# A change to a kernel

A Trainium2 kernel in raw Bass. Each change is traced through the code before it is run; then its result is given, and at the end why.

## The inputs

From the reference program:

~~~python
kernel_name = 'mk_hybrid_d2_jaxref_r8_bd36d2'
~~~

The reference program's inputs, by name, type and shape:

~~~text
L0_attn_a_hidden_states: float32 [16, 256, 128]
L0_attn_a_Wq: float32 [1024, 128]
L0_attn_a_bq: float32 [1024]
L0_attn_a_Wk: float32 [1024, 128]
L0_attn_a_bk: float32 [1024]
L0_attn_a_Wv: float32 [1024, 128]
L0_attn_a_bv: float32 [1024]
L0_attn_a_Wo: float32 [128, 1024]
L0_attn_a_bo: float32 [128]
L0_attn_b_w_qkv: float32 [128, 384]
L0_attn_b_w_out: float32 [128, 128]
L0_ffn_w_gate: int32 [384, 128]
L0_ffn_w_up: int32 [384, 128]
L0_ffn_w_down: int32 [128, 384]
L1_attn_a_w_attn: float32 [384, 128]
L1_attn_a_w_proj: float32 [128, 128]
L1_attn_b_Wq: float32 [128, 128]
L1_attn_b_bq: float32 [128]
L1_attn_b_Wk: float32 [128, 128]
L1_attn_b_bk: float32 [128]
L1_attn_b_Wv: float32 [128, 128]
L1_attn_b_bv: float32 [128]
L1_attn_b_Wo: float32 [128, 128]
L1_attn_b_bo: float32 [128]
L1_attn_b_U: float32 [8, 8]
L1_attn_b_V: float32 [8, 8]
L1_ffn_w_gate: float32 [352, 128]
L1_ffn_w_up: float32 [352, 128]
L1_ffn_w_down: float32 [128, 352]
~~~

## The kernel

This version passes the check below. Parts that the changes do not touch are left out, as marked.

~~~python
from contextlib import ExitStack
import concourse.bass as bass
import numpy as np
from concourse import mybir
F32 = mybir.dt.float32
F32R = mybir.dt.float32r
BF16 = mybir.dt.bfloat16
I32 = mybir.dt.int32
ACT = mybir.ActivationFunctionType
ALU = mybir.AluOpType
AX = mybir.AxisListType
P = 128
SEQS, TOK, DIM = 16, 256, 128
TILES = TOK // P
BATCH = SEQS
RING = 2
FIRST = 2
HEADS = 16
BIG_D = 64
BIG = HEADS * BIG_D
CHUNKS = BIG // P
SD = DIM // HEADS
CHUNK = 64
# ... lines 24 to 27 left out
HID0, HID1 = 384, 352
H0C = HID0 // P
H1C = [P, P, HID1 - 2 * P]
# ... lines 31 to 37 left out
AHEAD = {"band": None, "causal": "ffn0", "chunk": "ffn0", "lowrank": "ffn1", "end": "ffn1"}
ATTENTIONS = ("band", "causal", "chunk", "lowrank")
SMALL = ("causal", "chunk", "lowrank")
CONSTANT = ("band", "lowrank")
UNITS = [(kind, b) for kind in (*ATTENTIONS, "end") for b in range(BATCH)]
SCORE_FILLS = {"band": 6, "causal": 6, "chunk": 2, "lowrank": 8}
# ... lines 44 to 49 stand in the diff
def forward_steps(kind):
    return norm_steps(AHEAD[kind]) + [("ffn", 1), ("hid", 1), ("ffn", 2), ("hid", 2)]
def finish_steps(kind):
    steps = [*(("quant", i) for i in range(len(QUANT_OPS))), ("ffn", 3)] if AHEAD[kind] == "ffn1" else []
    return steps + [("down",), ("res",)]
# ... lines 55 to 81 left out
def work(kind, step):
    name, i = step[0], step[-1] if len(step) > 1 else 0
    big, low, fp4 = kind == "band", kind == "lowrank", AHEAD[kind] == "ffn1"
    first = step[-1] == 0
    narrow = name == "S" and kind in ("band", "causal") and not first
    return {
# ... lines 88 to 97 left out
        "down": [("pe", 1.34)],
        "res": [("dve", 0.34), ("sp", 0.5)] if kind == "end" else [("dve", 1.35), ("pool", 0.85)],
        "qk": [("pe", 1.43), ("dve", 1.56), ("pool", 1.21)] if big else [("pe", 0.72 if low else 1.43)],
# ... lines 101 to 106 stand in the diff
        "score": [("pe", {"band": 0.78, "causal": 0.56 if i > 1 else 0.77, "chunk": 0.3, "lowrank": 0.24}.get(kind)), ("dve", 1.13)],
        "parts": [("pool", 1.0)],
        "nm": [("pe", 0.12), ("act", 0.28)],
        "S": [("pe", {"band": 0.99 if narrow else 1.74, "causal": 0.55 if narrow else 0.8, "chunk": 0.52, "lowrank": 0.48}.get(kind)),
# ... lines 111 to 118 left out
        "out": [("pe", 3.7 if big else 0.5), ("dve", 1.35), ("pool", 0.85)],
    }[name]
def needs(u, step, eng):
# ... lines 122 to 127 stand in the diff
            yield u, ("low", True), "dve"
        if step == ("ffn", 3):
            yield u, ("quant", 2), "pool"
        if name == "down":
            yield (u, ("ffn", 3), "act") if AHEAD[kind] == "ffn1" else (u, ("hid", 2), "dve")
# ... lines 133 to 235 left out
    if eng == "sp" and name == "stack":
        yield u, ("cast", 1), "pool"
        if u == BATCH:
            yield u, ("zero",), "pool"
        if u >= BATCH + RING:
            yield u - RING, LAST_S[UNITS[u - RING][0]], "pe"
# ... lines 242 to 248 stand in the diff
WAKE = {"pe": 0.05, "act": 0.03, "dve": 0.03, "pool": 0.07, "sp": 0.1}
LEAD = {
    "pe": {
        "tail": {"band": -1.574, "causal": 26.104, "chunk": 10.753, "lowrank": -0.884},
        "finish": {"causal": -2.336, "chunk": -0.206, "lowrank": -0.262, "end": -0.693},
# ... lines 254 to 281 left out
def released_by(u, step):
    name, small = step[0], UNITS[u][0] != "band"
# ... lines 284 to 290 left out
def queued():
    stages = {stage: [] for stage in STAGES}
    for u, (kind, _) in enumerate(UNITS):
        if kind != "band":
            stages["forward"] += [(u, step) for step in forward_steps(kind)]
            stages["finish"] += [(u, step) for step in finish_steps(kind)]
# ... lines 297 to 302 stand in the diff
    for stage, steps in stages.items():
        for u, step in steps:
            before_this = None
            for eng, time in work(UNITS[u][0], step):
                waits = [*needs(u, step, eng)] + [before_this] * (before_this is not None)
                queues[stage, eng].append((u, step, time, waits))
                before_this = (u, step, eng)
    earlier = {(u, step, eng): waits + [(*q[i - 1][:2], eng)] * (i > 0)
               for (_, eng), q in queues.items() for i, (u, step, _, waits) in enumerate(q)}
# ... lines 312 to 325 left out
def make_plan():
# ... lines 327 to 329 left out
    order, slots = {eng: [] for eng in ENGINES}, {}
    held = [[] for _ in range(SLOTS)]
    left = sum(len(q) for q in queues.values())
    while left:
        known = [(done[of[-1]] if of else 0.0, s) for s, of in enumerate(held) if not of or of[-1] in done]
        slot_at, slot = min(known) if known else (None, None)
# ... lines 336 to 358 left out
        (stage, eng), (u, step, time, _) = key, queues[key][heads[key]]
# ... lines 360 to 369 left out
ORDER, SLOT, MODEL_END = make_plan()
# ... lines 371 to 377 left out
FRONT_NO = numbered("pe", "front", lambda u, step: step[0] in FRONT_FILLS)
# ... lines 379 to 386 left out
def build(nc, a, out):
    ctx = ExitStack()
    with ctx:
        def sb(name, shape, dt=F32):
            return ctx.enter_context(nc.sbuf_tensor(name, shape, dt))
# ... lines 392 to 394 left out
        def sem(name, kept=False):
            s = ctx.enter_context(nc.semaphore(name))
            if not kept:
                loop_sems.append(s)
            return s
        ident = sb("ident", [P, P])
# ... lines 401 to 409 left out
                "chunk": sb("rope_chunk", [P, 2, TOK])}
        bias_qk = sb("bias_qk", [P, CHUNKS, 4])
        band_qk = [sb(f"band_qk{i}", [P, CHUNKS, 4, P], F32R) for i in range(2)]
        band_v = [sb(f"band_v{i}", [P, BIG], F32R) for i in range(2)]
        band_o = sb("band_o", [P, CHUNKS, DIM])
        small_qkv = {n: [sb(f"{n}_qkv{i}", [P, 5, P], F32R) for i in range(2)] for n in SMALL}
        small_o = {n: sb(f"{n}_o", [P, DIM]) for n in SMALL}
        low_bias = sb("low_bias", [P, 3])
        const_row = [sb(f"const_row{i}", [1, DIM]) for i in range(2)]
        const = {n: sb(f"const_{n}", [P, DIM]) for n in CONSTANT}
        int_gu = sb("int_gu", [P, H0C, 2, P], F32R)
        int_d = sb("int_d", [P, H0C, DIM])
        fp4_gu = [sb(f"fp4_gu{i}", [P, 2, HID1], F32R) for i in range(2)]
        fp4_d = sb("fp4_d", [P, 3, DIM])
        x = sb("x", [P, BATCH, TILES, DIM])
        stats6 = sb("stats6", [P, TILES, 6])
# ... lines 426 to 431 stand in the diff
        band_r = sb("band_r", [P, RING, CHUNKS, 2, TOK])
        band_rb = sb("band_rb", [P, CHUNKS, 2, TOK], BF16)
        band_va = sb("band_va", [P, RING, TILES, HEADS, BIG_D])
        parts = sb("parts", [P, 3, 2, TOK], BF16)
# ... lines 436 to 450 left out
        small_d = sb("small_d", [P, 2, TOK])
        ctxT = sb("ctxT", [P, CHUNKS, TOK])
        va_flat = band_va[:, 0].rearrange("p t h d -> p (t h d)")
# ... lines 454 to 462 left out
        at = 2 * half_r + TILES * HID1
# ... lines 464 to 467 left out
        NW = 6 * P + HID1
        rb_flat = band_rb[:].rearrange("p j q n -> p (j q n)").bitcast(F32)
        xq = rb_flat[:, 2 * NQ + 2 * NQ // BLOCK:2 * NQ + 2 * NQ // BLOCK + TOK].rearrange("p (t c) -> p t c", t=TILES)
        def quant_buffers(flat, n):
# ... lines 472 to 484 stand in the diff
        rstd_ready = sem("rstd_ready")
        xn_ready = sem("xn_ready")
        const_added = sem("const_added")
        front_full = sem("front_full")
        back_full = sem("back_full")
        slot_free = [sem(f"slot_free{i}") for i in range(SLOTS)]
        xh_ready = sem("xh_ready")
# ... lines 492 to 497 stand in the diff
        rest1 = sem("rest1")
        cast2 = sem("cast2")
# ... lines 500 to 516 left out
        dve_link = sem("dve_link")
        loads = [sem(f"load{i}", kept=True) for i in range(len(a["loads"]))]
        set_act = sem("set_act", kept=True)
# ... lines 520 to 525 stand in the diff
            def by_block(v):
                return v.rearrange("p (b e) -> p b e", e=BLOCK)
            def spread(v):
                return v.unsqueeze(2).to_broadcast([P, blocks, BLOCK])
            ops = (
                lambda: v.tensor_reduce(amax, by_block(src), axis=AX.X, op=ALU.max, apply_absolute_value=True),
                lambda: v.tensor_scalar(amax, amax, 1.0 / 6.0, 1e-12 / keep, ALU.mult, ALU.max),
                lambda: v.reciprocal(rs, amax),
                lambda: v.tensor_tensor(by_block(qx), by_block(src), spread(rs), ALU.mult),
                lambda: v.tensor_scalar(qp.bitcast(I32), qx.bitcast(I32), 0x7F800000, None, ALU.bitwise_and),
                lambda: v.tensor_scalar(qp, qp, 1.0, 1.5 * 2.0 ** 22, ALU.max, ALU.mult),
                lambda at, blocks: v.tensor_tensor(qx[:, at], qx[:, at], qp[:, at], ALU.add),
                lambda at, blocks: v.tensor_tensor(qx[:, at], qx[:, at], qp[:, at], ALU.subtract),
                lambda at, blocks: v.tensor_tensor(by_block(dst[:, at]), by_block(qx[:, at]),
                                                   amax[:, blocks].unsqueeze(2).to_broadcast([P, blocks.stop - blocks.start, BLOCK]), ALU.mult))
            for i in which:
                if i < 6:
                    last = ops[i]()
                    link(last)
                    continue
                for k in range(pieces):
                    part = slice(k * blocks // pieces, (k + 1) * blocks // pieces)
                    last = ops[i](slice(part.start * BLOCK, part.stop * BLOCK), part)
                    if i < len(ops) - 1 or k < pieces - 1:
                        link(last)
            return last
        staged = [0]
# ... lines 553 to 565 stand in the diff
        st_intd = probs_i[:, H0C * 2 * P:H0C * 3 * P]
        st_lb, st_bv = ctxT[:, 0, 0:3], ctxT[:, 1, 0:CHUNKS]
        st_bo = ctxT[0:1, 2, :].rearrange("p (a b) -> p a b", a=2)
# ... lines 569 to 601 stand in the diff
                nc.gpsimd.memset(minus_half[:], -0.5)
# ... lines 603 to 608 stand in the diff
            def _(dve):
                linked = [0]
                def link(ins):
                    linked[0] += 1
                    ins.then_inc(dve_link, 1)
                    dve.wait_ge(dve_link, linked[0])
# ... lines 615 to 641 stand in the diff
                link(split(low, st_lowf))
                link(nc.vector.tensor_copy(small_o["lowrank"][:], slots[:, 0, 512:512 + P]))
                nc.vector.tensor_copy(low_bias[:], slots[:, 0, 704:707]).then_inc(set_dve, 1)
                loaded(dve, "bo")
                dve.wait_ge(set_pe, 2)
# ... lines 647 to 662 stand in the diff
                    return nc.tensor.matmul(o, lhsT, rhs, start=start, stop=stop)
                loaded(pe, "low", "diag", "low_bias", "ident", "band_o", "bv")
                for i, d in enumerate((0, 0, 1)):
                    mm(slots[:, 0, i * P:(i + 1) * P], st_low[:, i, :], st_diag[:, d, :])
                    mm(slots[:, 0, 704 + i:705 + i], st_diag[:, d, :], st_lb[:, i:i + 1])
# ... lines 668 to 685 stand in the diff
        first_sem, last_sem = loop_sems[0].num, loop_sems[-1].num
        assert last_sem - first_sem + 1 == len(loop_sems)
        def clear_semaphores():
# ... lines 689 to 699 left out
        qbase = [before(u, {kind: 1 for kind in AHEAD if AHEAD[kind] == "ffn1"}) for u in range(n_units + 1)]
        def last_exp(u):
            return BACK_NO[u, LAST_S[UNITS[u][0]]]
        def slot(u, step):
            return slots[:, SLOT[u, step][0], :]
        def free_sem(u, step):
            return slot_free[SLOT[u, step][0]]
        def released(eng, u, step):
            eng.wait_ge(slot_free[SLOT[u, step][0]], SLOT[u, step][1] + 1)
# ... lines 709 to 716 left out
            if kind == "lowrank":
                return i // 4, 4 * (i % 4), 4, TOK
            return (0, 8 * i, 8, P) if i < 2 else (1, 4 * (i - 2), 4, TOK)
# ... lines 720 to 727 stand in the diff
                        sp.wait_ge(x_final, b + 1)
                        sp.dma_start(out[b].rearrange("(t p) c -> p t c", p=P), x[:, b]).then_inc(stored, 16)
                    if step != ("stack",):
                        return
                    s = sbase[u]
                    sp.wait_ge(split_done, s + 1)
                    if s:
                        sp.wait_ge(stack_loaded, 64 * s)
                    for part, t, n in ((0, 0, 3), (1, 3, 2), (2, 5, 1)):
                        sp.dma_start(scratch[0, t:t + n].rearrange("t p n -> p t n"),
                                     parts[:, part:part + 1, 0, :].to_broadcast([P, n, TOK])).then_inc(scratch_written, 16)
                    for t, n in ((0, 3), (3, 2), (5, 1)):
                        sp.dma_start(scratch[1, t:t + n].rearrange("t p n -> p t n"),
                                     parts[:, 0:n, 1, :]).then_inc(scratch_written, 16)
                    sp.wait_ge(scratch_written, WRITES * (s + 1))
                    sp.wait_ge(back_full, last_exp(max(u - RING, BATCH - RING) if s < RING else u - RING) + 1)
                    sp.wait_ge(stack_zeroed, 1)
                    for qk in range(2):
                        rows = scratch[qk].rearrange("t (d h) n -> (t d) h n", h=HEADS)
                        for half in range(2):
                            sp.dma_start(stack[qk][64 * half:64 * half + KROWS, b % RING],
                                         rows[:, half::2, :]).then_inc(stack_loaded, 16)
                walk("sp", front_half, None)
                sp.wait_ge(stored, 16 * BATCH)
            @block.gpsimd
            def _(pool):
# ... lines 754 to 759 left out
                def link(ins):
                    linked[0] += 1
                    ins.then_inc(pool_link, 1)
                    pool.wait_ge(pool_link, linked[0])
                def norm(u, ahead):
                    b = UNITS[u][1]
                    xn = xn_ffn if ahead else xn_attn
                    if ahead and u == BATCH:
                        pool.wait_ge(pv_done, gbase[BATCH - RING + 1])
                    elif ahead and qbase[u]:
                        pool.wait_ge(xq_scaled, qbase[u])
                    elif u > BATCH * ahead:
                        pool.wait_ge(front_full, FRONT_NO[u - 1, ("xT", ahead)] + 1)
                    pool.wait_ge(rstd_ready, RSTD_NO[u, ahead] + 1)
                    for t in range(TILES):
                        nc.gpsimd.tensor_scalar(xn[:, t, :], x[:, b, t, :], mean_var[:, b, t, 0:1],
                                                rstd[:, b, t:t + 1], ALU.subtract, ALU.mult).then_inc(xn_ready, 1)
                def negated_maxima(u):
# ... lines 778 to 784 left out
                    src, rest = nmx[:, u % 2], nmx_d[:]
# ... lines 786 to 789 left out
                    nc.gpsimd.tensor_tensor(p3, twice(rest), p2, ALU.subtract).then_inc(nm_ready, 1)
                def clear_values():
                    pool.wait_ge(pv_done, gbase[BATCH])
                    link(nc.gpsimd.memset(small_va, 0.0))
                    nc.gpsimd.memset(small_va[:, :, :, :, SD:SD + 1].rearrange("p b t h d -> p (b t h) d"), 1.0).then_inc(values_clear, 1)
                def front_half(u, step):
# ... lines 796 to 802 left out
                    if step == ("rope",) and kind != "lowrank":
                        pool.wait_ge(rope_ready, 2 * (sbase[u] + 1))
                        nc.gpsimd.tensor_tensor(small_r, small_r, small_d[:], ALU.add).then_inc(rot_ready, 1)
# ... lines 806 to 811 left out
                    if step == ("zero",):
                        pool.wait_ge(back_full, last_exp(BATCH - RING) + 1)
                        nc.gpsimd.memset(band_flat[:, 0:2 * half_r], 0.0).then_inc(stack_zeroed, 1)
                    if step == ("xq", 1):
                        pool.wait_ge(xq_scaled, qbase[u] + 1)
# ... lines 817 to 826 left out
                    if kind == "band" and step[0] == "qk":
# ... lines 828 to 832 left out
                        part = rope_part[:, n % 2]
# ... lines 834 to 848 left out
            def _(act):
# ... lines 850 to 855 left out
                def ffn(u, i):
                    kind = AHEAD[UNITS[u][0]]
                    n, F = FRONT_NO[u, ("ffn", i)], slot(u, ("ffn", i))
# ... lines 859 to 867 left out
                    else:
                        act.wait_ge(front_full, n + 1)
                        F = F.rearrange("p (t c) -> p t c", t=TILES)
# ... lines 871 to 874 left out
                             F[0:H1C[2], :, 2 * P:3 * P]).then_inc(free_sem(u, ("ffn", i)), 1)
# ... lines 876 to 949 left out
            def _(dve):
                linked = [0]
                def link(ins):
                    linked[0] += 1
                    ins.then_inc(dve_link, 1)
                    dve.wait_ge(dve_link, linked[0])
# ... lines 956 to 968 left out
                def low_part(u, ahead):
                    hi, lo = xT_ffn if ahead else xT_attn
                    dve.wait_ge(xh_ready, LOW_NO[u, ahead] + 1)
                    nc.vector.tensor_tensor(lo[:], slot(u, ("xT", ahead))[:, 0:TOK], hi[:], ALU.subtract).then_inc(free_sem(u, ("xT", ahead)), 1)
                def ffn(u, i):
                    kind = AHEAD[UNITS[u][0]]
                    F = slot(u, ("ffn", i))
# ... lines 976 to 984 left out
                    if kind == "ffn0":
                        w = 2 if i == 1 else 1
                        F = F[:, 0:512 * w].rearrange("p (w g c) -> p w g c", w=w, g=2)
# ... lines 988 to 994 left out
                    nc.vector.tensor_tensor(h_out, g_out, up, ALU.mult).then_inc(free_sem(u, ("ffn", i)), 1)
                def quantise_hidden(u, i):
                    if i == 0:
                        released(dve, u, ("ffn", 1))
                        released(dve, u, ("ffn", 2))
                        if qbase[u]:
                            dve.wait_ge(hq_ready, qbase[u])
# ... lines 1002 to 1004 left out
                def down(u):
                    n, b = FRONT_NO[u, ("down",)], UNITS[u][1]
                    dve.wait_ge(front_full, n + 1)
                    xb = x[:, b].rearrange("p t c -> p (t c)")
                    scale = 0.5 / 127.0 ** 3 if AHEAD[UNITS[u][0]] == "ffn0" else 0.5
                    nc.vector.scalar_tensor_tensor(xb, slot(u, ("down",))[:, 0:TOK], scale, xb, ALU.mult, ALU.add).then_inc(free_sem(u, ("down",)), 1)
# ... lines 1011 to 1017 left out
                def maxima(u, step):
# ... lines 1019 to 1021 left out
                    dve.wait_ge(front_full, FRONT_NO[u, step] + 1)
                    src = slot(u, step).rearrange("p (a j w) -> p a j w", a=2, w=width)
                    dst = nmx[:, u % 2, t, h:h + heads].rearrange("p (j a) -> p a j", a=2)
                    nc.vector.tensor_reduce(dst, src, axis=AX.X, op=ALU.max, negate=True).then_inc(free_sem(u, step), 1)
                def three_parts(out3, src, rest, done):
# ... lines 1027 to 1032 left out
                    nc.vector.tensor_tensor(p3, twice(rest), p2, ALU.subtract).then_inc(done, 1)
                def front_half(u, step):
# ... lines 1035 to 1044 left out
                    if name == "st":
                        if b == 0:
                            dve.wait_ge(x0_loaded, 16 * FIRST)
                        if b == FIRST:
                            dve.wait_ge(x_loaded, 16 * (BATCH - FIRST))
# ... lines 1050 to 1052 left out
                    if kind == "band" and name == "qk":
# ... lines 1054 to 1057 left out
                        dve.wait_ge(front_full, n + 1)
# ... lines 1059 to 1066 left out
                        dve.sem_inc(free_sem(u, step), 1)
                    if name == "rope":
                        n = FRONT_NO[u, ("qk", 0)]
                        dve.wait_ge(front_full, n + 1)
                        if sbase[u]:
                            dve.wait_ge(split_done, sbase[u])
                        F = slot(u, ("qk", 0)).rearrange("p (qk rot c) -> p rot qk c", qk=2, rot=2)
                        if kind == "lowrank":
                            link(nc.vector.tensor_scalar(small_r[:, 0], F[:, 0, 0], low_bias[:, 0:1], None, ALU.add))
                            link(nc.vector.tensor_scalar(small_r[:, 1], F[:, 0, 1], low_bias[:, 1:2], None, ALU.add))
                            dve.sem_inc(free_sem(u, ("qk", 0)), 1)
                            dve.sem_inc(rot_ready, 1)
                        else:
                            for i, products in enumerate((small_r, small_d[:])):
                                nc.vector.tensor_tensor(products, F[:, i], twice(rope[kind][:, i]), ALU.mult).then_inc(rope_ready, 1)
                            dve.wait_ge(rope_ready, 2 * (sbase[u] + 1))
# ... lines 1083 to 1088 stand in the diff
                    if name == "den":
                        n = BACK_NO[u, step]
                        dve.wait_ge(back_full, n + 1)
                        den = slot(u, step)[:, 0:TOK].rearrange("p (t j r) -> p t j r", t=TILES, j=4)[:, :, :, 0:GROUPS]
                        nc.vector.reciprocal(rden[:].rearrange("p t (g j) -> p t j g", g=GROUPS), den).then_inc(free_sem(u, step), 1)
                        released(dve, u, step)
                        three_parts(rd3, rden[:], nmx_r[:], rden_ready)
                    if name == "scale":
                        n, g = BACK_NO[u, step], step[1]
                        dve.wait_ge(back_full, n + 1)
                        part = ctxT[:, 2 * g:2 * g + 2, :]
                        nc.vector.tensor_tensor(part, slot(u, step).rearrange("p (c n) -> p c n", c=2)[:, :, 0:TOK], part, ALU.mult).then_inc(free_sem(u, step), 1)
                    if name == "ctx":
# ... lines 1102 to 1105 left out
                        nc.vector.tensor_tensor(ctxn[:, t, :].rearrange("p (h d) -> p h d", d=SD), view[:, :, 0:SD],
                                                rden[:, t, :].unsqueeze(2).to_broadcast([P, HEADS, SD]), ALU.mult).then_inc(free_sem(u, step), 1)
                    if name == "out":
# ... lines 1109 to 1113 left out
                        nc.vector.tensor_tensor(xb, slot(u, step)[:, 0:TOK], xb, ALU.add).then_inc(free_sem(u, step), 1)
# ... lines 1115 to 1118 left out
            def _(pe):
                def mm(o, lhsT, rhs, start=True, stop=True, shared=False):
                    return nc.tensor.matmul(o, lhsT, rhs, start=start, stop=stop, skip_group_check=shared)
# ... lines 1122 to 1129 left out
                def take(u, step):
                    at, filled = SLOT[u, step]
                    if filled:
                        pe.wait_ge(slot_free[at], filled)
                    return slots[:, at, :]
# ... lines 1135 to 1140 left out
                def transposed_norm(u, ahead):
                    F = take(u, ("xT", ahead))
                    if ahead and AHEAD[UNITS[u][0]] == "ffn1":
                        pe.wait_ge(xq_ready, qbase[u] + 1)
                    else:
                        pe.wait_ge(xn_ready, 2 * (XN_NO[u, ahead] + 1))
                    src = xq if ahead and AHEAD[UNITS[u][0]] == "ffn1" else xn_ffn if ahead else xn_attn
                    for t in range(TILES):
                        last = nc.tensor.transpose(F[:, t * P:(t + 1) * P], src[:, t, :], ident[:])
                    last.then_inc(front_full, 1)
                def ffn(u, i):
                    kind = AHEAD[UNITS[u][0]]
                    if i < 3:
                        F = take(u, ("ffn", i))
                        released(pe, u, ("xT", True))
                        if kind == "ffn0":
                            for j in ((0, 1) if i == 1 else (2,)):
                                for g in range(2):
                                    o = F[:, (j % 2) * 512 + g * TOK:(j % 2) * 512 + (g + 1) * TOK]
# ... lines 1160 to 1165 stand in the diff
                    else:
                        F = take(u, ("ffn", 3))
                        pe.wait_ge(hq_ready, qbase[u] + 1)
# ... lines 1169 to 1171 left out
                        last.then_inc(front_full, 1)
                def down(u):
                    kind = AHEAD[UNITS[u][0]]
                    F = take(u, ("down",))
# ... lines 1176 to 1183 left out
                    for t in range(TILES):
                        for j, n in enumerate(rows):
                            last = mm(F[:, t * P:(t + 1) * P], hid[0:n, j, t * P:(t + 1) * P], w[0:n, j, :], j == 0, j == 2)
                    last.then_inc(front_full, 1)
                def front_half(u, step):
                    kind, b = UNITS[u]
# ... lines 1190 to 1195 stand in the diff
                        transposed_norm(u, step[1])
                    if name == "score":
                        row_scores(u, step)
                    if name in ("qk", "v"):
                        F = take(u, step)
# ... lines 1201 to 1214 left out
                        last.then_inc(front_full, 1)
                def row_scores(u, step):
                    kind, b = UNITS[u]
                    F = take(u, step)
                    t, h0, heads, width = score_part(kind, step[1])
                    if kind == "band":
                        pe.wait_ge(band_cast, (b + 1) * CHUNKS)
# ... lines 1222 to 1227 left out
                    for h in range(h0, h0 + heads):
                        at = (h - h0) // 2 * width
# ... lines 1230 to 1236 left out
                        if kind == "chunk":
                            for c in range(2):
                                at = slice(t * P + c * CHUNK, t * P + (c + 1) * CHUNK)
# ... lines 1240 to 1242 left out
                    last.then_inc(front_full, 1)
                def scores(u, step):
# ... lines 1245 to 1248 left out
                    F = take(u, step)
# ... lines 1250 to 1261 left out
                    for pair in zip(heads[0::2], heads[1::2]):
                        at = (pair[0] - heads[0]) // 2 * width
# ... lines 1264 to 1278 left out
                def values(u, g):
# ... lines 1280 to 1303 left out
                    if kind == "band":
                        for cc in range(2):
                            for kt in range(2):
                                for tile in range(2):
                                    i = 2 * cc + tile
                                    p, at = probs_of(i, kt)
                                    o = ctx_ps[64 * tile:64 * tile + 64, 0, cc * TOK:(cc + 1) * TOK]
                                    mm(o[:, at], band_va[:, b % RING, kt, 4 * g + i, :], p, kt == 0, kt == 1)
                        for kt in range(2):
                            for i in range(4):
                                p, at = probs_of(i, kt)
                                last = mm(ctx_ps[32 * i:32 * i + 32, 1, at], one_col[:, GROUPS - 1 - g:GROUPS - 1 - g + 32], p, g == 0 and kt == 0, True, shared=True)
                    else:
                        for kt in range(2):
                            for i in range(4):
                                p, at = probs_of(i, kt)
# ... lines 1320 to 1327 left out
                def back_half(u, step):
# ... lines 1329 to 1369 left out
                    if name == "out":
# ... lines 1371 to 1373 left out
                        for t in range(TILES):
                            o = B[:, t * P:(t + 1) * P]
                            for j in range(chunks):
                                w = band_o[:, j, :] if kind == "band" else small_o[kind][:]
                                src = ctxT[:, j if kind == "band" else 4, t * P:(t + 1) * P]
# ... lines 1379 to 1387 left out
def _layout(inputs):
# ... lines 1389 to 1414 left out
    qk = w4.transpose(3, 1, 0, 2).reshape(P, 2, CHUNKS * 2 * P)
# ... lines 1416 to 1424 left out
    small = []
# ... lines 1426 to 1432 left out
    diag = np.zeros((3, P, P), np.float32)
# ... lines 1434 to 1436 left out
        diag[1, s, s] = v["L1_attn_b_V"]
        diag[2, s, s] = v["L1_attn_b_U"]
    d["diag"] = diag.transpose(1, 0, 2)
    d["low_bias"] = np.stack([v["L1_attn_b_bq"], v["L1_attn_b_bk"], v["L1_attn_b_bv"]], 1)
    gu = np.stack([v["L0_ffn_w_gate"], v["L0_ffn_w_up"]]).reshape(2, H0C, P, DIM)
    d["int_gu"] = gu.transpose(3, 1, 0, 2).reshape(P, H0C * 2 * P)
# ... lines 1443 to 1451 stand in the diff
    arrays = _layout(inputs)
    nc = bacc.Bacc("TRN2", target_bir_lowering=False, num_devices=1)
    a = {"loads": _LOADS}
# ... lines 1455 to 1460 left out
~~~

## The check

Each version is built for the chip and then run in the instruction-level simulator with its race detector on. The run must end, and the outputs must be finite and agree with the reference within bounds. A version can fail by a data race, a semaphore race, a deadlock, NaN or inf, wrong values, a read of memory that it has not written, or a refusal by the build. The simulator fills memory that was never written with NaN and refuses most reads of bytes that still belong to an earlier tile. The race detector takes semaphore waits and drains, with what follows from them, as order. Queue order serves between TensorE's matmuls and transposes, except in the row-tile case below; on another engine it does not order a compute instruction's write after an earlier compute instruction's read, whatever the distance. It also counts as data races, when nothing orders them, two engines on one PSUM bank and 32-partition quadrant, reads included; two matmuls from different row tiles of one tiling mode into one bank and quadrant; and two Pool instructions in which different Q7 cores both read or both write the same 16 partitions, the cores being counted from each operand's start partition. A wait on an engine's compute instruction covers its earlier compute instructions. Most reads of SBUF or PSUM bytes last written under another tensor's name are refused, padding included.

## Change 1, to the kernel above

~~~diff
--- before.py
+++ after.py
@@ -44,6 +44,7 @@
 EXP_FILLS = {"band": 2, "causal": 2, "chunk": 1, "lowrank": 2}
 EXP_GROUPS = {"band": 4, "causal": 4, "chunk": 2, "lowrank": 4}
 SLOTS = 3
+WEIGHTS_AT = 5
 def norm_steps(ahead):
     quantised = [("xq", i) for i in range(len(XQ_OPS))] if ahead == "ffn1" else []
     return [("xn", bool(ahead)), *quantised, ("xT", bool(ahead)), ("low", bool(ahead))]
@@ -101,6 +102,8 @@
         "rope": [("dve", 0.8)] if low else [("dve", 1.3), ("pool", 1.25)],
         "cast": [("act", 0.52)] if big else [("act", 0.52), ("pool", 1.1)],
         "clear": [("pool", 3.0)],
+        "fp4q": [("dve", 4.3)],
+        "fp4t": [("pe", 0.4), ("dve", 0.8 if i == 2 else 1.15)],
         "zero": [("pool", 4.5)],
         "stack": [("sp", 7.6)],
         "v": [("pe", 1.4), ("act", 0.92)] if big else [("pe", 0.67), ("act", 0.28)],
@@ -122,6 +125,8 @@
     kind, name = UNITS[u][0], step[0]
     same = u and AHEAD[UNITS[u - 1][0]] == AHEAD[kind]
     if eng == "pe":
+        if name == "fp4t":
+            yield u, ("fp4q", step[1]), "dve"
         if name == "xT":
             yield u, ("xq", 1) if step[1] and AHEAD[kind] == "ffn1" else ("xn", step[1]), "pool"
         if name == "ffn" and step[1] < 3:
@@ -242,7 +247,7 @@
 LAST_S = {kind: ("S", EXP_GROUPS[kind] - 1, n - 1) for kind, n in EXP_FILLS.items()}
 LAST_V = {kind: ("V", n - 1) for kind, n in EXP_GROUPS.items()}
 BACK_FILLS = ("nm", "S", "den", "rden", "scale", "ctx", "ctxT", "out")
-FRONT_FILLS = ("xT", "ffn", "down", "qk", "v", "score")
+FRONT_FILLS = ("xT", "ffn", "down", "qk", "v", "score", "fp4t")
 ENGINES = ("pe", "act", "dve", "pool", "sp")
 STAGES = ("tail", "finish", "forward", "operands", "maxima", "back")
 SETTLE = {"pe": 0.18, "act": 0.12, "dve": 0.1, "pool": 0.08, "sp": 4.0}
@@ -297,6 +302,9 @@
         if kind != "end":
             for stage, steps in (("operands", operand_steps), ("maxima", maxima_steps), ("back", back_steps), ("tail", tail_steps)):
                 stages[stage] += [(u, step) for step in steps(kind)]
+    for i in range(3):
+        at = stages["operands"].index((WEIGHTS_AT + i, ("st",)))
+        stages["operands"][at:at] = [(WEIGHTS_AT + i, ("fp4q", i)), (WEIGHTS_AT + i, ("fp4t", i))]
     at = stages["operands"].index((BATCH, ("stack",)))
     stages["operands"][at:at] = [(BATCH, ("clear",)), (BATCH, ("zero",))]
     queues = {(stage, eng): [] for stage in stages for eng in ENGINES}
@@ -426,6 +434,7 @@
         mean_var = sb("mean_var", [P, BATCH, TILES, 2])
         var_eps = sb("var_eps", [P, BATCH, TILES])
         rstd = sb("rstd", [P, BATCH, TILES])
+        fp4_raw = sb("fp4_raw", [P, 6 * P + HID1])
         xn_attn = sb("xn", [P, TILES, DIM])
         xT_attn = [sb(f"xT{i}", [P, TOK], F32R) for i in range(2)]
         rope_part = sb("rope_part", [P, 2, 2, 2, TOK])
@@ -472,13 +481,15 @@
             cuts = [0, n, 2 * n, 2 * n + n // BLOCK, 2 * n + 2 * n // BLOCK]
             return [flat[:, lo:hi] for lo, hi in zip(cuts, cuts[1:])]
         hidden_q = quant_buffers(rb_flat, NQ)
+        part_words = parts[:].rearrange("p a b n -> p (a b n)").bitcast(F32)
+        weight_q = [small_d[:].rearrange("p a n -> p (a n)"), part_words[:, 0:3 * P], part_words[:, 3 * P:3 * P + 64], part_words[:, 3 * P + 64:3 * P + 128]]
         tokens_q = quant_buffers(va_flat[:, TOK + 1024:], TOK)
         slots = ps("slots", [P, SLOTS, 1024])
         ctx_ps = ps("ctx_ps", [P, TILES, 512])
         WRITES = 16 * 6
         scratch = nc.dram_tensor("scratch", [2, TERMS, P, TOK], BF16, kind="Internal").ap()
-        x0_loaded = sem("x0_loaded")
-        x_loaded = sem("x_loaded")
+        x0_loaded = sem("x0_loaded", kept=True)
+        x_loaded = sem("x_loaded", kept=True)
         x_final = sem("x_final")
         stored = sem("stored")
         var_ready = sem("var_ready")
@@ -492,6 +503,7 @@
         part_ready = sem("part_ready")
         band_sum = sem("band_sum")
         band_cast = sem("band_cast")
+        weights_quantised = sem("weights_quantised")
         rope_ready = sem("rope_ready")
         rot_ready = sem("rot_ready")
         cast1 = sem("cast1")
@@ -520,6 +532,7 @@
         set_dve = sem("set_dve", kept=True)
         set_pe = sem("set_pe", kept=True)
         set_ones = sem("set_ones", kept=True)
+        set_high = sem("set_high", kept=True)
         def quantise(v, link, buffers, dst, src, n, keep, which, pieces=1):
             blocks = n // BLOCK
             qx, qp, amax, rs = (buf[:, 0:k] for buf, k in zip(buffers, (n, n, blocks, blocks)))
@@ -553,13 +566,11 @@
         def stage(n):
             staged[0] += n
             return band_flat[:, staged[0] - n:staged[0]]
-        st_qk = stage(CHUNKS * 4 * P // 2)
+        st_qk = [stage(CHUNKS * 4 * P // 2), va_flat]
         st_v = stage(BIG)
         st_small = stage(2 * 5 * P).rearrange("p (a b c) -> p a b c", a=2, b=5)
         st_low = stage(4 * P).rearrange("p (a b) -> p a b", a=4)
         st_diag = stage(3 * P).rearrange("p (a b) -> p a b", a=3)
-        st_fp4 = stage(NW)
-        st_fp4q = stage(NW)
         st_lowf = stage(3 * P)
         probs_i = probs[:].rearrange("p a b c d -> p (a b c d)").bitcast(I32)
         st_int = probs_i[:, 0:H0C * 2 * P]
@@ -569,33 +580,40 @@
         targets = {
             "ident": ident[:], "ident_bf": ident_bf[:], "mask": mask[:], "pick": pick[:], "one_col": one_col[:],
             "rope_band": rope["band"][:], "rope_causal": rope["causal"][:], "rope_chunk": rope["chunk"][:],
-            "bias_qk": bias_qk[:], "band_qk_a": st_qk, "band_v": st_v, "band_o": band_o[:],
+            "bias_qk": bias_qk[:], "band_qk_a": st_qk[0], "band_qk_b": st_qk[1], "band_v": st_v, "band_o": band_o[:],
             "small": st_small, "causal_o": small_o["causal"][:], "chunk_o": small_o["chunk"][:],
             "low": st_low, "diag": st_diag, "low_bias": st_lb, "bv": st_bv, "bo": st_bo,
             "int_gu": st_int, "int_d": st_intd,
         }
+        def qk_half(part, i):
+            half = CHUNKS // 2
+            return band_qk[part][:, i * half:(i + 1) * half].rearrange("p a b c -> p (a b c)")
         def loaded(eng, *names):
             for n in names:
                 eng.wait_ge(loads[a["loads"].index(n)], 16)
+        def load_tokens(sp, b, landed):
+            sp.dma_start(x[:, b], a["x"][b].rearrange("(t p) c -> p t c", p=P)).then_inc(landed, 16)
         with nc.Block() as block:
             @block.sync
             def _(sp):
                 for n in a["loads"]:
                     if n in targets:
                         sp.dma_start(targets[n], a[n]).then_inc(loads[a["loads"].index(n)], 16)
-                sp.wait_ge(set_dve, 1)
-                sp.dma_start(st_qk, a["band_qk_b"]).then_inc(loads[a["loads"].index("band_qk_b")], 16)
-                sp.wait_ge(loads[a["loads"].index("band_qk_b")], 16)
+                    if n == "bo":
+                        for b in range(FIRST):
+                            load_tokens(sp, b, x0_loaded)
+                for b in range(FIRST, BATCH):
+                    load_tokens(sp, b, x_loaded)
             @block.gpsimd
             def _(pool):
-                nc.gpsimd.memset(st_fp4, 0.0).then_inc(set_act, 1)
+                nc.gpsimd.memset(fp4_raw[:], 0.0).then_inc(set_act, 1)
                 pool.wait_ge(set_act, 1)
                 for n, (lo, hi) in {"fp4_g": (0, 3), "fp4_u": (3, 6)}.items():
                     i = a["loads"].index(n)
-                    pool.dma_start(st_fp4[:, lo * P:(lo + 2) * P].rearrange("p (t c) -> p t c", t=2),
+                    pool.dma_start(fp4_raw[:, lo * P:(lo + 2) * P].rearrange("p (t c) -> p t c", t=2),
                                    a[n][0:2 * P, :].rearrange("(t p) c -> p t c", p=P)).then_inc(loads[i], 16)
-                    pool.dma_start(st_fp4[0:H1C[2], (lo + 2) * P:(lo + 3) * P], a[n][2 * P:HID1, :]).then_inc(loads[i], 16)
-                pool.dma_start(st_fp4[:, 6 * P:NW], a["fp4_d"]).then_inc(loads[a["loads"].index("fp4_d")], 16)
+                    pool.dma_start(fp4_raw[0:H1C[2], (lo + 2) * P:(lo + 3) * P], a[n][2 * P:HID1, :]).then_inc(loads[i], 16)
+                pool.dma_start(fp4_raw[:, 6 * P:NW], a["fp4_d"]).then_inc(loads[a["loads"].index("fp4_d")], 16)
                 nc.gpsimd.memset(ones[:], 1.0).then_inc(set_ones, 1)
                 nc.gpsimd.memset(nm3[:], 0.0)
                 nc.gpsimd.memset(rd3[:], 0.0)
@@ -603,6 +621,15 @@
                 nc.gpsimd.memset(eps[:], EPS)
             @block.scalar
             def _(act):
+                loaded(act, "band_qk_a")
+                nc.scalar.activation(qk_half(0, 0), st_qk[0], ACT.Copy).then_inc(set_high, 1)
+                loaded(act, "band_v")
+                nc.scalar.activation(band_v[0][:], st_v, ACT.Copy).then_inc(set_high, 1)
+                loaded(act, "band_qk_b")
+                nc.scalar.activation(qk_half(0, 1), st_qk[1], ACT.Copy).then_inc(set_high, 1)
+                loaded(act, "small")
+                for i, n in enumerate(("causal", "chunk")):
+                    nc.scalar.activation(small_qkv[n][0][:], st_small[:, i], ACT.Copy).then_inc(set_high, 1)
                 loaded(act, "pick")
                 nc.scalar.activation(wide_pick[:], pick[:].unsqueeze(2).to_broadcast([P, HEADS, BIG_D]), ACT.Copy)
             @block.vector
@@ -615,27 +642,17 @@
                 def split(parts, src):
                     link(nc.vector.tensor_copy(parts[0], src))
                     return nc.vector.tensor_tensor(parts[1], src, parts[0], ALU.subtract)
-                half = CHUNKS // 2
-                loaded(dve, "band_qk_a")
-                flat = [w[:, 0:half].rearrange("p a b c -> p (a b c)") for w in band_qk]
-                split(flat, st_qk).then_inc(set_dve, 1)
-                loaded(dve, "band_v")
-                link(split([w[:] for w in band_v], st_v))
-                loaded(dve, "small")
+                def low_part(high, low, src, n):
+                    dve.wait_ge(set_high, n)
+                    link(nc.vector.tensor_tensor(low, src, high, ALU.subtract))
+                low_part(qk_half(0, 0), qk_half(1, 0), st_qk[0], 1)
+                low_part(*(w[:] for w in band_v), st_v, 2)
+                low_part(qk_half(0, 1), qk_half(1, 1), st_qk[1], 3)
                 for i, n in enumerate(("causal", "chunk")):
-                    link(split([w[:] for w in small_qkv[n]], st_small[:, i]))
+                    low_part(*(w[:] for w in small_qkv[n]), st_small[:, i], 4 + i)
                 loaded(dve, "int_gu", "int_d")
                 link(nc.vector.tensor_copy(int_gu[:].rearrange("p a b c -> p (a b c)"), st_int))
                 link(nc.vector.tensor_copy(int_d[:].rearrange("p a b -> p (a b)"), st_intd))
-                loaded(dve, "fp4_d")
-                for n in ("fp4_g", "fp4_u"):
-                    dve.wait_ge(loads[a["loads"].index(n)], 32)
-                for i in range(2):
-                    at = slice(i * NW // 2, (i + 1) * NW // 2)
-                    last = quantise(nc.vector, link, hidden_q, st_fp4q[:, at], st_fp4[:, at], NW // 2, 1.0, range(9))
-                    if i == 0:
-                        link(last)
-                last.then_inc(set_dve, 1)
                 dve.wait_ge(set_pe, 1)
                 link(nc.vector.tensor_copy(st_lowf, slots[:, 0, 0:3 * P]))
                 low = [w[:, 0:3, :].rearrange("p a b -> p (a b)") for w in small_qkv["lowrank"]]
@@ -647,16 +664,8 @@
                 for i in range(2):
                     nc.vector.tensor_tensor(const_row[i][:], slots[0:1, 1, 512 * i:512 * i + P], st_bo[:, i], ALU.add).then_inc(set_dve, 1)
                 dve.wait_ge(set_pe, 3)
-                for i in range(2):
-                    link(split([w[:, i, :] for w in fp4_gu], ctx_ps[:, i, 0:HID1]))
-                link(nc.vector.tensor_copy(fp4_d[:, 0:2, :].rearrange("p a b -> p (a b)"), slots[:, 2, 0:2 * P]))
-                link(nc.vector.tensor_copy(fp4_d[0:H1C[2], 2, :], slots[0:H1C[2], 2, 2 * P:3 * P]))
-                dve.wait_ge(set_pe, 4)
                 for i, n in enumerate(CONSTANT):
                     nc.vector.tensor_copy(const[n][:], slots[:, 1, 512 * i + P:512 * i + 2 * P])
-                loaded(dve, "band_qk_b")
-                flat = [w[:, half:CHUNKS].rearrange("p a b c -> p (a b c)") for w in band_qk]
-                link(split(flat, st_qk))
             @block.tensor
             def _(pe):
                 def mm(o, lhsT, rhs, start=True, stop=True):
@@ -668,18 +677,10 @@
                 mm(slots[:, 0, 512:512 + P], st_diag[:, 2, :], st_low[:, 3, :]).then_inc(set_pe, 1)
                 for j in range(CHUNKS):
                     mm(slots[0:1, 1, 0:P], st_bv[:, j:j + 1], band_o[:, j, :], j == 0, j == CHUNKS - 1)
+                pe.wait_ge(set_dve, 1)
+                mm(slots[0:1, 1, 512:512 + P], low_bias[:, 2:3], small_o["lowrank"][:]).then_inc(set_pe, 1)
+                pe.wait_ge(set_ones, 1)
                 pe.wait_ge(set_dve, 3)
-                mm(slots[0:1, 1, 512:512 + P], low_bias[:, 2:3], small_o["lowrank"][:]).then_inc(set_pe, 1)
-                for i in range(2):
-                    for j, n in enumerate(H1C):
-                        nc.tensor.transpose(ctx_ps[:, i, j * P:j * P + n],
-                                            st_fp4q[0:n, (3 * i + j) * P:(3 * i + j + 1) * P], ident[0:n, 0:n])
-                for j, n in enumerate(H1C):
-                    last = nc.tensor.transpose(slots[0:n, 2, j * P:(j + 1) * P],
-                                               st_fp4q[:, 6 * P + j * P:6 * P + j * P + n], ident[:])
-                last.then_inc(set_pe, 1)
-                pe.wait_ge(set_ones, 1)
-                pe.wait_ge(set_dve, 5)
                 for i in range(2):
                     last = mm(slots[:, 1, 512 * i + P:512 * i + 2 * P], ones[:], const_row[i][:])
                 last.then_inc(set_pe, 1)
@@ -720,8 +721,6 @@
         with nc.Block() as block:
             @block.sync
             def _(sp):
-                for b in range(BATCH):
-                    sp.dma_start(x[:, b], a["x"][b].rearrange("(t p) c -> p t c", p=P)).then_inc(x_loaded if b >= FIRST else x0_loaded, 16)
                 def front_half(u, step):
                     kind, b = UNITS[u]
                     if kind == "end" and step == ("res",):
@@ -1083,6 +1082,24 @@
                             dve.sem_inc(free_sem(u, ("qk", 0)), 1)
                     if name == "score":
                         maxima(u, step)
+                    if name == "fp4q":
+                        i = step[1]
+                        if i == 0:
+                            loaded(dve, "fp4_d")
+                            for n in ("fp4_g", "fp4_u"):
+                                dve.wait_ge(loads[a["loads"].index(n)], 32)
+                        piece = fp4_raw[:, 3 * P * i:3 * P * (i + 1) if i < 2 else 6 * P + HID1]
+                        quantise(nc.vector, link, weight_q, piece, piece, 3 * P if i < 2 else HID1, 1.0, range(9)).then_inc(weights_quantised, 1)
+                    if name == "fp4t":
+                        i = step[1]
+                        F = slot(u, step)
+                        dve.wait_ge(front_full, FRONT_NO[u, step] + 1)
+                        if i < 2:
+                            link(nc.vector.tensor_copy(fp4_gu[0][:, i, :], F[:, 0:HID1]))
+                            nc.vector.tensor_tensor(fp4_gu[1][:, i, :], F[:, 0:HID1], fp4_gu[0][:, i, :], ALU.subtract).then_inc(free_sem(u, step), 1)
+                        else:
+                            link(nc.vector.tensor_copy(fp4_d[:, 0:2, :].rearrange("p a b -> p (a b)"), F[:, 0:2 * P]))
+                            nc.vector.tensor_copy(fp4_d[0:H1C[2], 2, :], F[0:H1C[2], 2 * P:3 * P]).then_inc(free_sem(u, step), 1)
                 def back_half(u, step):
                     kind, b = UNITS[u]
                     name = step[0]
@@ -1160,6 +1177,9 @@
                                     mm(o, int_gu[:, j, g, :], xT_ffn[0][:], True, False)
                                     last = mm(o, int_gu[:, j, g, :], xT_ffn[1][:], False, True)
                         else:
+                            if not qbase[u] and i == 1:
+                                for k in range(3):
+                                    released(pe, WEIGHTS_AT + k, ("fp4t", k))
                             for g in range(2):
                                 last = mm_split(F[:, g * 512:g * 512 + HID1], tokens(xT_ffn, i - 1), [w[:, g, :] for w in fp4_gu])
                         last.then_inc(front_full, 1)
@@ -1190,6 +1210,16 @@
                     name = step[0]
                     if name == "ffn":
                         ffn(u, step[1])
+                    if name == "fp4t":
+                        i = step[1]
+                        F = take(u, step)
+                        pe.wait_ge(weights_quantised, i + 1)
+                        for j, n in enumerate(H1C):
+                            if i < 2:
+                                last = nc.tensor.transpose(F[:, j * P:j * P + n], fp4_raw[0:n, (3 * i + j) * P:(3 * i + j + 1) * P], ident[0:n, 0:n])
+                            else:
+                                last = nc.tensor.transpose(F[0:n, j * P:(j + 1) * P], fp4_raw[:, 6 * P + j * P:6 * P + j * P + n], ident[:])
+                        last.then_inc(front_full, 1)
                     if name == "down":
                         down(u)
                     if name == "xT":
@@ -1443,9 +1473,9 @@
     d["int_d"] = v["L0_ffn_w_down"].T.reshape(H0C, P, DIM).transpose(1, 0, 2).reshape(P, H0C * DIM)
     d["fp4_g"], d["fp4_u"], d["fp4_d"] = v["L1_ffn_w_gate"], v["L1_ffn_w_up"], v["L1_ffn_w_down"]
     return {k: np.ascontiguousarray(w) for k, w in d.items()}
-_LOADS = ["low", "diag", "low_bias", "ident", "band_qk_a", "band_v", "small", "band_o", "bv", "bo", "int_gu", "int_d",
+_LOADS = ["low", "diag", "low_bias", "ident", "band_qk_a", "band_v", "band_qk_b", "small", "band_o", "bv", "bo", "int_gu", "int_d",
           "fp4_g", "fp4_u", "fp4_d", "bias_qk", "ident_bf", "mask", "pick", "one_col", "rope_band", "rope_causal", "rope_chunk",
-          "causal_o", "chunk_o", "band_qk_b"]
+          "causal_o", "chunk_o"]
 def kernel(**inputs):
     import concourse.bacc as bacc
     from concourse.bass_utils import run_bass_kernel_spmd
~~~

### Trace

1. Hunks in order.
 - `WEIGHTS_AT = 5`: a constant.
 - `work`: entries for `fp4q` (DVE) and `fp4t` (PE, DVE).
 - `needs`: PE `fp4t` after DVE `fp4q`.
 - `FRONT_FILLS` gains `fp4t`.
 - `queued`: inserts the six steps before the `st` of units 5, 6, 7 in `operands`.
 - `fp4_raw` [128, 1120] F32.
 - `weight_q` over `small_d` and `parts`; `x0_loaded` and `x_loaded` become kept.
 - `weights_quantised` (loop), `set_high` (kept).
 - Staging: `st_qk` is a pair, the second being `va_flat`; `st_fp4` and `st_fp4q` go.
 - Setup SP: tokens loaded there. Pool: DMAs into `fp4_raw`. ACT: five high parts. DVE: low parts; fp4 work and second-half wait removed. PE: transposes removed, counts renumbered.
 - Main SP: token loads removed. DVE and PE: the two new steps, with a wait before the first fp4 `ffn`.
 - `_LOADS`: `band_qk_b` moved.

2. Kept semaphores. Is the loop range still contiguous for `assert last_sem - first_sem + 1 == len(loop_sems)`? The two newly kept ones are the first two of the printed semaphore list, so the range starts at `x_final`. `weights_quantised` lies inside the range; `set_high` comes after `dve_link`, among kept ones. The assertion holds on printed lines. Token DMAs may be in flight at the clear, and their semaphores are not in the range.

3. Tokens. `x0_loaded` gets 2 x 16 = 32 and DVE waits `16 * FIRST` = 32 at b = 0. `x_loaded` gets 14 x 16 = 224 and b = 2 waits 224. Full totals are awaited, as the Trainium skill's DMA page demands. Nothing printed in setup uses `x` as staging.

4. Staging sizes. `CHUNKS * 4 * P // 2` = 2048; `va_flat` is 2·16·64 = 2048 of `band_va`. `qk_half(part, i)` is 4·4·128 = 2048. `band_qk_b` lands in `band_va` and is read under that name by ACT and DVE. Its later users are in the second block.

5. Setup ACT and DVE. ACT waits a load, copies, and increments `set_high`: qk_a 1, v 2, qk_b 3, causal 4, chunk 5. DVE waits 1, 2, 3, 4+0, 4+1. One engine's compute instructions increment in order, and a wait on one covers that engine's earlier compute instructions. DVE no longer waits on the DMA semaphores, but ACT's wait precedes its increment, so the order carries. High parts go into F32R tensors and the low part is `src - high`, so the split is consistent whatever the rounding.

6. Setup counts. DVE increments `set_dve` at `low_bias` (1) and the two `const_row` adds (2, 3). PE waits 1 before reading `low_bias` and `small_o["lowrank"]`, the latter linked earlier, and waits 3 before reading `const_row`. `set_pe`: 1 after the `slots[:, 0]` products, 2 after the bias row, 3 after the `ones` product. DVE waits 1, 2, 3. Slot 1's two banks: DVE reads row 0 after `set_pe` 2; PE writes `512 * i + P` only after `set_dve` 3, hence after those reads. No bank conflict.

7. Does the end of setup lose an order? The last DVE instructions are now unlinked `const` copies. ACT's `wide_pick` and Pool's `eps` memset also end that block unsignalled. The block boundary and lines 689 to 699, left out in part, carry that order; the removed tail did not provide it for those engines. No printed line shows `const` treated differently.

8. `fp4_raw` bytes. Pool memsets all 1120 columns and waits `set_act` 1 before its DMAs. Gate and up fill 0:768 (rows 0:96 of each third chunk), `fp4_d` fills 768:1120. DVE waits `fp4_d` 16 and `fp4_g`, `fp4_u` 32 each, both DMAs' totals. `loads` is kept, so the clear does not touch it. Rows 96:128 are zero, and `1e-12` keeps the reciprocal finite.

9. Quantising pieces. i = 0: 0:384; i = 1: 384:768; i = 2: 768:1120 with n = 352. The old halves were 560 wide, so BLOCK must divide 560, 384 and 352; 16 gives 24, 24, 22 blocks, inside the 64-word `amax`. `small_d` has 512 words and needs 384; `parts` is 3·2·256 BF16 = 768 words and `weight_q` ends at 512. Source and destination coincide: is the source overwritten early? Op 3 reads it and is linked; op 8 alone writes it. With `pieces=1`, ops 0 to 7 are linked and op 8 returns for `weights_quantised`. Row blocks start afresh at each 128-wide chunk, so scales match the old ones.

10. Does the unlinked op 8 race with the next DVE writer of `amax`, `qx` or `piece`? After fp4q(i), PE waits `weights_quantised` i+1, transposes, and increments `front_full`; DVE's fp4t(i) waits that. In the DVE `operands` queue fp4t(0) stands before fp4q(1), and fp4t(2) before unit 16's `rope`. So the next writer of the scratch on DVE has a semaphore path back to op 8. Other engines: in the causal and chunk units Pool's `small_d` use waits `rope_ready`, incremented by DVE's rope; the cast into `parts` uses `small_r`, whose rotation Pool finishes only behind that same wait. Lines of the cast are left out, but its data dependency runs through rope. No band line printed touches `small_d` or `parts`.

11. Transposes. i < 2: input `[n, 128]`, `ident[0:n, 0:n]`, output `[128, n]` at `j * P`, covering 0:352, and DVE reads `0:HID1`. i = 2: input `[128, n]`, output rows 0:n; DVE reads all rows of 0:256 and rows 0:96 of 256:384. Every element read was written. `take` waits for the slot; DVE releases it on its last read, the earlier one being linked. The low half reads `fp4_gu[0]` after its linked copy. One release per fill keeps `slot_free` counting.

12. Consumer. The first fp4 unit is 48 (`lowrank`, `qbase` 0). At i == 1 PE waits `released(pe, WEIGHTS_AT + k, ("fp4t", k))` for k = 0, 1, 2, covering both `fp4_gu` parts and `fp4_d`, used later in PE order by `down`. Units 5 to 7 are far ahead, so no cycle arises. The rest of `released_by` and most of `make_plan` are left out; `fp4t` is in `FRONT_FILLS`, so it is numbered, and whether the release engine defaults to DVE cannot be read.

13. Removed initialisation: `ctx_ps`, slot 2 and `band_rb` are no longer written in setup. `values` writes ctx_ps bank 0 over 512 columns and bank 1 over 256 columns on all four quadrants, starting with `g == 0 and kt == 0`; `scale` reads 0:TOK. The quantiser writes each buffer before reading it. SBUF grows by 4480 bytes per partition; the total cannot be formed.

14. Weighing. The riskiest new access is the scratch in `small_d` and `parts` together with in-place `fp4_raw`; it closes with `pe.wait_ge(weights_quantised, i + 1)` followed by DVE's `front_full` wait. Remaining doubt lies in the space and in the unseen scheduler lines. No printed line yields a fault, so a pass is expected.

Verdict before the run: it passes the check (chance of passing: 79 in 100).

### Result

The version failed with a data race.

~~~text
RaceCondition: Single-core race (core 0)
READ(rope_band) without proper synchronization with prior op WRITE(rope_band) that updates load21 to 16, but this READ only waited on load21 >= 0. The prior op is SDMA packets on HWDGE queue of SP (qSPDynamicHW) engines 0,1,2,3,4,5,6,7,8,9,10,11,12,13,14,15 (#20 on engine 0).
Prior Instruction I-72 :  SP DMACopy out=[dt.float32@rope_band_set:[[512, 128], [1, 512]]] in=[dt.float32@in_rope_band_set:[[512, 128], [1, 512]]] queue=qSPDynamicHW mode=Copy oob_is_err=True cce_op=AluOpType.bypass single_packet=False ant_dge_precooked=True  update:S[load21]+=16
Current Instruction I-6924 : DVE TensorScalarPtr wait:S[front_full]>=2 out=[dt.float32@rope_part_set:[[2048, 128], [1, 256]]] in=[dt.float32@slots_set+1024:[[3072, 128], [1, 256]], dt.float32@bias_qk_set:[[32, 128], [1, 1]], dt.float32@rope_band_set:[[512, 128], [1, 256]]] op0=AluOpType.add reverse0=False op1=AluOpType.mult reverse1=False apply_transpose=False is_tensor_scalar_addr=False is_scalar_tensor_tensor=True is_tensor_tensor_scan=False negate_second_output=False  update:S[part_ready]++1
~~~

## Trying a fix

DVE's `TensorScalarPtr`, after `front_full` >= 2, reads `rope_band` with no order behind SP's DMA, whose completion raises `load21` to 16. Index 21 of the new `_LOADS` is `rope_band`. Before the change, SP issued `band_qk_b` last and DVE waited for it in setup; its increment is ordered after earlier writes on each DMA engine, so that wait covered all SP loads. The change moved `band_qk_b` to index 6 and removed the closing wait. The last setup wait in SP order is now ACT's `pick`, index 19. Nothing covers `one_col`, `rope_band`, `rope_causal`, `rope_chunk`, `causal_o` and `chunk_o`. A repair needs their completion before main-block readers on any engine. Waiting beside `pick` serves all through the likely barrier between blocks, without holding setup for `x_loaded`.

~~~diff
--- before.py
+++ after.py
@@ -631,5 +631,5 @@
                 for i, n in enumerate(("causal", "chunk")):
                     nc.scalar.activation(small_qkv[n][0][:], st_small[:, i], ACT.Copy).then_inc(set_high, 1)
-                loaded(act, "pick")
+                loaded(act, "bias_qk", "ident_bf", "mask", "pick", "one_col", "rope_band", "rope_causal", "rope_chunk", "causal_o", "chunk_o")
                 nc.scalar.activation(wide_pick[:], pick[:].unsqueeze(2).to_broadcast([P, HEADS, BIG_D]), ACT.Copy)
             @block.vector
~~~

ACT awaits 16 on every SP load that had no wait of its own, before `wide_pick` and the end of setup. These loads depend on no engine's work, so no cycle arises, and neither bytes nor semaphores are added. The token DMAs may still be in flight. The first run stopped early in the main block, so a fault in the `fp4q` or `fp4t` steps, or in slot release, could still be hidden; this is the main doubt. Chance of passing: 80 in 100.

The patched version passed the check.

The run confirms that the ordering fault is gone and that no further one shows; the patched version was not run on a chip. The patch cures the fault. It gives up overlap of the last tables with the main block's start; the waits on `bias_qk`, `ident_bf` and `mask` repeat what `pick` covers. "Nothing covers" is too wide: from `b == FIRST` DVE's wait for `x_loaded` covers all six tables. The barrier between the blocks was inferred, since lines 689 to 699 are left out in part. The passing run agrees with it, though it does not prove it: the added waits stand on ACT and the reported read is DVE's, so some order reaches from ACT to DVE.

## Why change 1 failed

The Trainium skill's DMA page gives the rule: a DMA's semaphore increment lands only after every earlier write of that SDMA engine. The full 16 of a 16-engine DMA therefore covers the earlier transfers of the same queue on those engines, and none issued later. In the earlier kernel, SP's and DVE's setup waits on `band_qk_b` protected the tables.

A chip is exposed too: the same page gives completion semaphores as the order that a kernel has, and none awaited before the read covers the table. Whether it would really arrive late is not run.

The trace in hindsight. Step 1's SP line says "tokens loaded there" and leaves out the deleted SP waits. Step 7 then asks whether the end of setup loses an order, but looks only at unlinked compute instructions. It says "the removed tail did not provide it for those engines", never asking what that tail did for DMAs. The block boundary that it names orders the engines' instructions but does not stand in for a wait on SP's DMAs; step 2 itself notes that token DMAs "may be in flight at the clear".

The printed code sufficed to raise the doubt: list the names passed to `loaded` in setup and set them against the new `_LOADS`. `rope_band` stands after `pick` and is used for unit 0, before the `x_loaded` wait at `b == FIRST` could cover it. The line of that read is left out; the message shows it.

Step 5 checked waits only for the five reworked weights, and step 13 considered removed initialisation but not removed waits. Step 14's "No printed line yields a fault" is therefore false: the printed deletions of the closing waits yield this one.

To carry over. When a change moves or deletes a DMA or a wait on one, list every earlier transfer that relied on that wait and find what now covers each before the first use of its bytes.
